# Layer-0 attention: mask addition of the transposed scores shared between the vector engine and the tensor engine

A Trainium2 kernel in raw Bass, reviewed for correctness before it was run.

## The reference

~~~python
import numpy as np
import jax
import jax.numpy as jnp
def _softmax(x, axis=-1):
    return jax.nn.softmax(x, axis=axis)
def _gelu(x):
    return jax.nn.gelu(x, approximate=True)
def _silu(x):
    return jax.nn.silu(x)
def _sigmoid(x):
    return jax.nn.sigmoid(x)
def _layernorm(x, axis=-1, eps=1e-05):
    m = jnp.mean(x, axis=axis, keepdims=True)
    v = jnp.var(x, axis=axis, keepdims=True)
    return (x - m) / jnp.sqrt(v + eps)
def _scatter_add(tgt, idx, src, axis=0):
    return tgt.at[idx].add(src)
def _segment_sum(src, seg, n):
    return jax.ops.segment_sum(src, seg, n)
kernel_name = 'mk_flamingo_gated_d2_seqx_r4_26f819'
def setup_inputs(seed: int=0):
    np.random.seed(seed)
    _w = jnp.asarray
    def _rec_inputs():
        import jax
        import jax.numpy as jnp
        _rk = jax.random.key(seed)
        x = 7.22e-05 + 1 * jax.random.normal(jax.random.fold_in(_rk, 1), (16, 256, 256), jnp.float32)
        _lenS = 256 - jax.random.randint(jax.random.fold_in(_rk, 7), (16,), 0, max(1, 256 // 4) + 1, jnp.int32)
        _lenS2 = 256 - jax.random.randint(jax.random.fold_in(_rk, 8), (16,), 0, max(1, 256 // 4) + 1, jnp.int32)
        _ctx_1024P = jax.random.normal(jax.random.fold_in(_rk, 11), (16, 16, 256), jnp.float32)
        _ctx_1024c = jax.random.dirichlet(jax.random.fold_in(_rk, 511), 0.3 * jnp.ones((16,), jnp.float32), (16, 256))
        _ctx_1024t = jnp.einsum('bsk,bkd->bsd', _ctx_1024c, _ctx_1024P)
        _ctx_1024t = _ctx_1024t * jax.lax.rsqrt(jnp.mean(jnp.square(_ctx_1024t)) + 1e-12) * 0.953939
        ctx_1024 = 4.13588e-05 + 0.999923 * (_ctx_1024t + 0.3 * jax.random.normal(jax.random.fold_in(_rk, 611), (16, 256, 256), jnp.float32))
        _validS = jnp.arange(256)[None, :] < _lenS[:, None]
        _validS2 = jnp.arange(256)[None, :] < _lenS2[:, None]
        _causal = jnp.tril(jnp.ones((256, 256), dtype=bool))
        mask_SxS2_ff0 = jnp.where(jnp.ones((256, 256), dtype=bool), 0.0, -1000000000.0).astype(jnp.float32)
        mask_BxS2_bf0 = jnp.logical_not(jnp.ones((16, 256), dtype=bool))
        _g = jax.random.normal(jax.random.fold_in(_rk, 9001), (2, 2), jnp.float32)
        _g = jnp.sign(_g) * jnp.maximum(jnp.abs(_g), 1.0) + (_g == 0) * 1.0
        g_xattn = _g[0]
        g_ffn = _g[1]
        return (x, ctx_1024, mask_SxS2_ff0, mask_BxS2_bf0, g_xattn, g_ffn)
    x, ctx_1024, mask_SxS2_ff0, mask_BxS2_bf0, g_xattn, g_ffn = _rec_inputs()
    def _L0_xattn_setup():
        import jax, jax.numpy as jnp
        import numpy as np
        D_MODEL = 256
        NUM_HEADS = 16
        HEAD_DIM = D_MODEL // NUM_HEADS
        B, TQ, TK = (4, 512, 512)
        key = jax.random.key(seed)
        ks = jax.random.split(key, 6)
        s = 1.0 / np.sqrt(D_MODEL)
        return {'x_q': jax.random.normal(ks[0], (B, TQ, D_MODEL), dtype=jnp.float32), 'x_kv': jax.random.normal(ks[1], (B, TK, D_MODEL), dtype=jnp.float32), 'attn_mask': jnp.zeros((TQ, TK), dtype=jnp.float32), 'key_padding_mask': jnp.zeros((B, TK), dtype=bool), 'Wq': jax.random.normal(ks[2], (D_MODEL, D_MODEL), dtype=jnp.float32) * s, 'Wk': jax.random.normal(ks[3], (D_MODEL, D_MODEL), dtype=jnp.float32) * s, 'Wv': jax.random.normal(ks[4], (D_MODEL, D_MODEL), dtype=jnp.float32) * s, 'Wo': jax.random.normal(ks[5], (D_MODEL, D_MODEL), dtype=jnp.float32) * s}
    _L0_xattn_all = _L0_xattn_setup()
    _L0_xattn_in = {k: v for k, v in _L0_xattn_all.items() if k in ('Wq', 'Wk', 'Wv', 'Wo')}
    del _L0_xattn_all
    def _L0_ffn_setup():
        import jax, jax.numpy as jnp
        import numpy as np
        TOP_K = 2
        key = jax.random.key(seed)
        ks = jax.random.split(key, 5)
        B, S, D, I, E = (4, 128, 256, 1024, 8)
        x = jax.random.normal(ks[0], (B, S, D), dtype=jnp.float32)
        gate_w = jax.random.normal(ks[1], (E, D), dtype=jnp.float32) * 0.02
        w1 = jax.random.normal(ks[2], (E, I, D), dtype=jnp.float32) * 0.02
        w2 = jax.random.normal(ks[3], (E, D, I), dtype=jnp.float32) * 0.02
        w3 = jax.random.normal(ks[4], (E, I, D), dtype=jnp.float32) * 0.02
        return {'x': x, 'gate_w': gate_w, 'w1': w1, 'w2': w2, 'w3': w3}
    _L0_ffn_all = _L0_ffn_setup()
    _L0_ffn_in = {k: v for k, v in _L0_ffn_all.items() if k in ('gate_w', 'w1', 'w2', 'w3')}
    del _L0_ffn_all
    def _L1_xattn_setup():
        import jax, jax.numpy as jnp
        import numpy as np
        D_MODEL = 256
        N_HEADS = 16
        D_K = D_MODEL // N_HEADS
        key = jax.random.key(seed)
        ks = jax.random.split(key, 11)
        B, S = (2, 512)
        scale = 1.0 / np.sqrt(D_MODEL)
        return {'query': jax.random.normal(ks[0], (B, S, D_MODEL), jnp.float32), 'key': jax.random.normal(ks[1], (B, S, D_MODEL), jnp.float32), 'value': jax.random.normal(ks[2], (B, S, D_MODEL), jnp.float32), 'w_q': jax.random.normal(ks[3], (D_MODEL, D_MODEL), jnp.float32) * scale, 'b_q': jnp.zeros((D_MODEL,), jnp.float32), 'w_k': jax.random.normal(ks[4], (D_MODEL, D_MODEL), jnp.float32) * scale, 'b_k': jnp.zeros((D_MODEL,), jnp.float32), 'w_v': jax.random.normal(ks[5], (D_MODEL, D_MODEL), jnp.float32) * scale, 'b_v': jnp.zeros((D_MODEL,), jnp.float32), 'w_o': jax.random.normal(ks[6], (D_MODEL, D_MODEL), jnp.float32) * scale, 'b_o': jnp.zeros((D_MODEL,), jnp.float32)}
    _L1_xattn_all = _L1_xattn_setup()
    _L1_xattn_in = {k: v for k, v in _L1_xattn_all.items() if k in ('w_q', 'b_q', 'w_k', 'b_k', 'w_v', 'b_v', 'w_o', 'b_o')}
    del _L1_xattn_all
    def _L1_ffn_setup():
        import jax, jax.numpy as jnp
        import numpy as np
        HIDDEN = 256
        INNER = 1024
        def _weight_quant(w):
            scale = 1.0 / jnp.clip(jnp.mean(jnp.abs(w)), 1e-05)
            wq = jnp.clip(jnp.round(w * scale), -1.0, 1.0) / scale
            return w + jax.lax.stop_gradient(wq - w)
        def _act_quant(x):
            scale = 127.0 / jnp.clip(jnp.max(jnp.abs(x), axis=-1, keepdims=True), 1e-05)
            xq = jnp.clip(jnp.round(x * scale), -128.0, 127.0) / scale
            return x + jax.lax.stop_gradient(xq - x)
        def _bitlinear(x, w):
            return jnp.einsum('bsi,oi->bso', _act_quant(x), _weight_quant(w))
        key = jax.random.key(seed)
        k0, k1, k2, k3 = jax.random.split(key, 4)
        x = jax.random.normal(k0, (4, 512, HIDDEN), dtype=jnp.float32)
        w_gate = jax.random.normal(k1, (INNER, HIDDEN), dtype=jnp.float32) / np.sqrt(HIDDEN)
        w_up = jax.random.normal(k2, (INNER, HIDDEN), dtype=jnp.float32) / np.sqrt(HIDDEN)
        w_down = jax.random.normal(k3, (HIDDEN, INNER), dtype=jnp.float32) / np.sqrt(INNER)
        return {'x': x, 'w_gate': w_gate, 'w_up': w_up, 'w_down': w_down}
    _L1_ffn_all = _L1_ffn_setup()
    _L1_ffn_in = {k: v for k, v in _L1_ffn_all.items() if k in ('w_gate', 'w_up', 'w_down')}
    del _L1_ffn_all
    return {'x': x, 'ctx_1024': ctx_1024, 'mask_SxS2_ff0': mask_SxS2_ff0, 'mask_BxS2_bf0': mask_BxS2_bf0, 'g_xattn': g_xattn, 'g_ffn': g_ffn, 'L0_xattn_Wq': _L0_xattn_in['Wq'], 'L0_xattn_Wk': _L0_xattn_in['Wk'], 'L0_xattn_Wv': _L0_xattn_in['Wv'], 'L0_xattn_Wo': _L0_xattn_in['Wo'], 'L0_ffn_gate_w': _L0_ffn_in['gate_w'], 'L0_ffn_w1': _L0_ffn_in['w1'], 'L0_ffn_w2': _L0_ffn_in['w2'], 'L0_ffn_w3': _L0_ffn_in['w3'], 'L1_xattn_w_q': _L1_xattn_in['w_q'], 'L1_xattn_b_q': _L1_xattn_in['b_q'], 'L1_xattn_w_k': _L1_xattn_in['w_k'], 'L1_xattn_b_k': _L1_xattn_in['b_k'], 'L1_xattn_w_v': _L1_xattn_in['w_v'], 'L1_xattn_b_v': _L1_xattn_in['b_v'], 'L1_xattn_w_o': _L1_xattn_in['w_o'], 'L1_xattn_b_o': _L1_xattn_in['b_o'], 'L1_ffn_w_gate': _L1_ffn_in['w_gate'], 'L1_ffn_w_up': _L1_ffn_in['w_up'], 'L1_ffn_w_down': _L1_ffn_in['w_down']}
def reference(x, ctx_1024, mask_SxS2_ff0, mask_BxS2_bf0, g_xattn, g_ffn, L0_xattn_Wq, L0_xattn_Wk, L0_xattn_Wv, L0_xattn_Wo, L0_ffn_gate_w, L0_ffn_w1, L0_ffn_w2, L0_ffn_w3, L1_xattn_w_q, L1_xattn_b_q, L1_xattn_w_k, L1_xattn_b_k, L1_xattn_w_v, L1_xattn_b_v, L1_xattn_w_o, L1_xattn_b_o, L1_ffn_w_gate, L1_ffn_w_up, L1_ffn_w_down):
    import jax
    import jax.numpy as jnp
    def _L0_xattn_ref(x_q, x_kv, attn_mask, key_padding_mask, Wq, Wk, Wv, Wo):
        import jax, jax.numpy as jnp
        import numpy as np
        D_MODEL = 256
        NUM_HEADS = 16
        HEAD_DIM = D_MODEL // NUM_HEADS
        B, TQ, TK = (4, 512, 512)
        b, tq, d = x_q.shape
        tk = x_kv.shape[1]
        h, hd = (NUM_HEADS, HEAD_DIM)
        q = (x_q @ Wq.T).reshape(b, tq, h, hd).transpose(0, 2, 1, 3)
        k = (x_kv @ Wk.T).reshape(b, tk, h, hd).transpose(0, 2, 1, 3)
        v = (x_kv @ Wv.T).reshape(b, tk, h, hd).transpose(0, 2, 1, 3)
        scores = jnp.einsum('bhqd,bhkd->bhqk', q, k) / jnp.sqrt(jnp.float32(hd))
        scores = scores + attn_mask
        scores = jnp.where(key_padding_mask[:, None, None, :], -jnp.inf, scores)
        w = jax.nn.softmax(scores, axis=-1)
        out = jnp.einsum('bhqk,bhkd->bhqd', w, v)
        out = out.transpose(0, 2, 1, 3).reshape(b, tq, d)
        return out @ Wo.T
    def _L0_ffn_ref(x, gate_w, w1, w2, w3):
        import jax, jax.numpy as jnp
        import numpy as np
        TOP_K = 2
        bsz, seq, dim = x.shape
        xt = x.reshape(-1, dim)
        scores = jnp.einsum('td,ed->te', xt, gate_w)
        probs = jax.nn.softmax(scores, axis=-1)
        expert_weights, expert_indices = jax.lax.top_k(probs, TOP_K)
        expert_weights = expert_weights / expert_weights.sum(-1, keepdims=True)
        x1 = jax.nn.silu(jnp.einsum('ti,eoi->teo', xt, w1))
        x3 = jnp.einsum('ti,eoi->teo', xt, w3)
        expert_outs = jnp.einsum('teo,eio->tei', x1 * x3, w2)
        sel = jnp.take_along_axis(expert_outs, expert_indices[:, :, None], axis=1)
        out = jnp.einsum('tai,ta->ti', sel, expert_weights)
        return out.reshape(bsz, seq, dim)
    def _L1_xattn_ref(query, key, value, w_q, b_q, w_k, b_k, w_v, b_v, w_o, b_o):
        import jax, jax.numpy as jnp
        import numpy as np
        D_MODEL = 256
        N_HEADS = 16
        D_K = D_MODEL // N_HEADS
        B, S, _ = query.shape
        def proj(x, w, b):
            y = jnp.einsum('bsd,ed->bse', x, w) + b
            return y.reshape(B, -1, N_HEADS, D_K).transpose(0, 2, 1, 3)
        q = proj(query, w_q, b_q)
        k = proj(key, w_k, b_k)
        v = proj(value, w_v, b_v)
        scores = jnp.einsum('bhqd,bhkd->bhqk', q, k) / np.sqrt(D_K)
        attn = jax.nn.softmax(scores, axis=-1)
        out = jnp.einsum('bhqk,bhkd->bhqd', attn, v)
        out = out.transpose(0, 2, 1, 3).reshape(B, S, D_MODEL)
        out = jnp.einsum('bsd,ed->bse', out, w_o) + b_o
        return out
    def _L1_ffn_ref(x, w_gate, w_up, w_down):
        import jax, jax.numpy as jnp
        import numpy as np
        HIDDEN = 256
        INNER = 1024
        def _weight_quant(w):
            scale = 1.0 / jnp.clip(jnp.mean(jnp.abs(w)), 1e-05)
            wq = jnp.clip(jnp.round(w * scale), -1.0, 1.0) / scale
            return w + jax.lax.stop_gradient(wq - w)
        def _act_quant(x):
            scale = 127.0 / jnp.clip(jnp.max(jnp.abs(x), axis=-1, keepdims=True), 1e-05)
            xq = jnp.clip(jnp.round(x * scale), -128.0, 127.0) / scale
            return x + jax.lax.stop_gradient(xq - x)
        def _bitlinear(x, w):
            return jnp.einsum('bsi,oi->bso', _act_quant(x), _weight_quant(w))
        gate = jax.nn.silu(_bitlinear(x, w_gate))
        up = _bitlinear(x, w_up)
        return _bitlinear(gate * up, w_down)
    x = x + jnp.tanh(g_xattn[0]) * _L0_xattn_ref(_layernorm(x, axis=-1), ctx_1024, mask_SxS2_ff0, mask_BxS2_bf0, L0_xattn_Wq, L0_xattn_Wk, L0_xattn_Wv, L0_xattn_Wo)
    x = x + jnp.tanh(g_ffn[0]) * _L0_ffn_ref(_layernorm(x, axis=-1), L0_ffn_gate_w, L0_ffn_w1, L0_ffn_w2, L0_ffn_w3)
    x = x + jnp.tanh(g_xattn[1]) * _L1_xattn_ref(_layernorm(x, axis=-1), ctx_1024, ctx_1024, L1_xattn_w_q, L1_xattn_b_q, L1_xattn_w_k, L1_xattn_b_k, L1_xattn_w_v, L1_xattn_b_v, L1_xattn_w_o, L1_xattn_b_o)
    x = x + jnp.tanh(g_ffn[1]) * _L1_ffn_ref(_layernorm(x, axis=-1), L1_ffn_w_gate, L1_ffn_w_up, L1_ffn_w_down)
    return x
_drawn_inputs = setup_inputs
def setup_inputs(seed=0):
    import zlib
    import numpy as np
    out = dict(_drawn_inputs(seed))
    spreads = {'mask_SxS2_ff0': (0.0, 0.8),
     'g_ffn': (-1.0, 0.6),
     'L1_xattn_b_q': (0.0, 0.437),
     'L1_xattn_b_k': (0.0, 0.8),
     'L1_xattn_b_v': (0.0, 0.1),
     'L1_xattn_b_o': (0.0, 0.1)}
    factors = {'L0_ffn_gate_w': 4.083, 'L0_ffn_w1': 3.625, 'L0_ffn_w2': 3.589, 'L0_ffn_w3': 3.589}
    for name, (base, spread) in spreads.items():
        noise = np.random.default_rng([zlib.crc32(name.encode()), seed]).standard_normal(out[name].shape)
        drawn = base * np.exp(spread * noise) if base else spread * noise
        out[name] = jnp.asarray(drawn.astype(out[name].dtype))
    for name, factor in factors.items():
        out[name] = (out[name] * factor).astype(out[name].dtype)
    return out
~~~

## The kernel before

This version passed the check below.

Parts that the change does not touch are left out, as marked.

~~~python
from contextlib import ExitStack
import numpy as np
import concourse.bass as bass
from concourse import mybir
F32, F16, BF16 = mybir.dt.float32, mybir.dt.float16, mybir.dt.bfloat16
I32, U32, U8 = mybir.dt.int32, mybir.dt.uint32, mybir.dt.uint8
ACT = mybir.ActivationFunctionType
ALU = mybir.AluOpType
X = mybir.AxisListType.X
P = 128
B, S, D = 16, 256, 256
TOK = B * S
H, HD = 16, 16
PAIRS = H // 2
C2 = D // P
E, INNER = 8, 1024
NI = INNER // P
WSC = 64.0
LOGIT = 1.0 / (WSC * WSC * 4.0)
SHIFT = 256.0
MASKED = -30000.0
TILE = 256
REGION = TOK + TILE
NT = (2 * TOK + E * (TILE - 1)) // TILE
NTP = 40
DATA, KPM, SHA = 96, 96, 97
STACK = 99
RND = 12582912.0
EPS = 1e-5
class Misc:
    SECOND = ("M1", "XT", "K", "Q", "V", "M0", "RK")
# ... lines 32 to 59 left out
def build(nc, a, out):
    ctx = ExitStack()
    with ctx:
        def sb(name, shape, dt):
            return ctx.enter_context(nc.sbuf_tensor(name, shape, dt))
        def pb(name, shape, dt):
            return ctx.enter_context(nc.psum_tensor(name, shape, dt))
        def sem(name):
            return ctx.enter_context(nc.semaphore(name))
        def dram(name, shape, dt):
            return nc.dram_tensor(name, shape, dt).ap()
# ... lines 71 to 79 left out
        psU = pb("psU", [P, 512], F32)
        psM = pb("psM", [P, 512], F32)
        psM16 = psM[:, :].bitcast(F16)
        psH = psT[:, :, :, :].rearrange("p a b n -> p (a b) n")
        psN = psH[:, 3]
        id32 = sb("id32", [P, P], F32)
        id16 = sb("id16", [P, P], F16)
        idb = sb("idb", [P, P], BF16)
        idmask = sb("idmask", [P, P], F16)
        lower = sb("lower", [P, P], F16)
        ones16 = sb("ones16", [P, P], F16)
        aw = sb("aw", [P, 2, 2, 4, C2, D], F16)
        bqk = sb("bqk", [P, 2, C2], F32)
        bv = sb("bv", [P, D], F32)
        bo = sb("bo", [P, D], F32)
        zero = sb("zero", [P, D], F32)
        zero16 = sb("zero16", [P, 2, 2 * D], F16)
        gts = sb("gts", [P, 4], F32)
        tg = sb("tg", [P, 4], F32)
        tg64 = sb("tg64", [P, 4], F32)
        gate = sb("gate", [P, C2, E], F32)
        gatehl = sb("gatehl", [P, 2, C2, E], F16)
        maskf = sb("maskf", [P, C2, S], F32)
        maskh = sb("maskh", [P, C2, S], F16)
        maskT = sb("maskT", [P, C2, S], F32)
        maxmask = sb("maxmask", [P, C2], F32)
        kpm8 = sb("kpm8", [B, S], U8)
        kpmh = sb("kpmh", [B, S], F16)
        kconst = sb("kconst", [2, 2, PAIRS * S], F16)
        qs = sb("qs", [P, 3, PAIRS, S], F16)
        ks = sb("ks", [P, 3, 2, PAIRS, S], F16)
        vv = sb("vv", [P, 3, C2, H, 32], F32)
        mx = sb("mx", [P, 2, C2, 8], F32)
        mt = sb("mt", [8, 2, S], F16)
        lnst = sb("lnst", [P, C2, 6], F32)
        lnmv = sb("lnmv", [P, C2, 2], F32)
        lnrs = sb("lnrs", [P, 2, C2], F32)
        l2st = sb("l2st", [P, C2, 6], F32)
        l2mv = sb("l2mv", [P, C2, 2], F32)
        l2rs = sb("l2rs", [P, 2, C2], F32)
        mhalf = sb("mhalf", [P, C2], F32)
        rden = sb("rden", [P, C2, H], F32)
        w8 = sb("w8", [P, E], F32)
        sc = sb("sc", [P, 2, C2, E], F32)
        eqm = sb("eqm", [P, C2, E], F32)
        top = sb("top", [P, 2, C2], F32)
        wmax = sb("wmax", [P, C2], F32)
# ... lines 127 to 133 left out
        OH = sb("OH", [P, B, 2 * C2 * E], F32)
        ROW = sb("ROW", [P, B, 2 * C2], F32)
        TOP = sb("TOP", [P, B, 2 * C2], F32)
        WAB = sb("WAB", [P, 2, B * C2], F32)
        POS = sb("POS", [P, B, 2 * C2], U32)
# ... lines 139 to 315 left out
        RF_TDIF = 4 + 1 + E + 4 + 2 + 1 + 2 * (E - 1) + 1 + 2 + 1
        RT = 18
        xh, xl = xhl[:, 0], xhl[:, 1]
        with nc.Block() as block:
# ... lines 320 to 336 left out
            def _(pool):
# ... lines 338 to 351 left out
                pool.affine_select(out=kconst[:], in_=kconst[:], compare_op=ALU.not_equal, fill=SHIFT, base=0,
                                   pattern=[[-1, 2], [0, PAIRS * S]], channel_multiplier=1)
                pool.iota(w8[:], [[-1, E]], base=E, channel_multiplier=0, allow_small_or_imprecise_dtypes=True)
                pool.iota(runb[:], [[REGION, E]], base=0, channel_multiplier=0, allow_small_or_imprecise_dtypes=True)
                pool.memset(mhalf[:], -0.5)
                pool.memset(zero[:], 0.0)
                pool.memset(zero16[:], 0.0).then_inc(s_const, 1)
                pool.memset(ks[:, :, :, :, :], 0.0).then_inc(s_const, 1)
                pool.wait_ge(s_const, 2)
                pool.memset(qs[KPM:KPM + 1, :, :, :], 1.0 / LOGIT).then_inc(s_const, 1)
                pool.wait_ge(s_const, 3)
                pool.memset(vv[:, :, :, :, HD + 1:32], 0.0)
# ... lines 364 to 374 left out
            @block.vector
            def _(dve):
                dve.wait_ge(s_set, 7 * 16)
                dve.tensor_reduce(maxmask[:], maskf[:], X, ALU.max).then_inc(s_dset, 1)
                dve.wait_ge(s_dset, 1)
                for c in range(C2):
                    dve.tensor_scalar(maskf[:, c], maskf[:, c], maxmask[:, c:c + 1], MASKED, ALU.subtract, ALU.max).then_inc(s_dset, 1)
                dve.wait_ge(s_dset, 3)
                dve.tensor_copy(maskh[:], maskf[:]).then_inc(s_dset, 1)
                dve.tensor_scalar(kpmh[:], kpm8[:], MASKED, None, ALU.mult).then_inc(s_kpm, 1)
                dve.tensor_scalar(bqk[:], bqk[:], WSC, None, ALU.mult)
                dve.wait_ge(s_tg, 1)
                dve.tensor_scalar(bo[:], bo[:], tg[:, 2:3], None, ALU.mult)
                dve.wait_ge(s_wh, 1)
                dve.scalar_tensor_tensor(out=gatehl[:, 1], in0=gate[:], scalar=WSC, in1=gatehl[:, 0], op0=ALU.mult, op1=ALU.subtract)
                for l in range(2):
                    dve.wait_ge(s_wh, l + 2)
                    dve.scalar_tensor_tensor(out=aw[:, l, 1].rearrange("p w c n -> p (w c n)"), in0=wld[:, l, :], scalar=WSC,
                                             in1=aw[:, l, 0].rearrange("p w c n -> p (w c n)"), op0=ALU.mult, op1=ALU.subtract)
                dve.wait_ge(s_maskt, 1)
                dve.tensor_scalar(maskT[:], psM[:, :].rearrange("p (c n) -> p c n", c=C2), 1.0 / LOGIT, None, ALU.mult)
            @block.tensor
            def _(pe):
                pe.wait_ge(s_const, 1)
                pe.wait_ge(s_dset, 3)
                for kc in range(C2):
                    for qc in range(C2):
                        last = pe.transpose(psM[:, kc * S + qc * P:kc * S + (qc + 1) * P], maskf[:, qc, kc * P:(kc + 1) * P], id32[:])
                last.then_inc(s_maskt, 1)
        def attention(L):
            misc = Misc(L, 0 if L == 0 else Misc(0, 0).end)
            xsrc, xres, xdst = (a["x"], a["x"], x1_d) if L == 0 else (x1_d, x2_d, x3_d)
            FULL = (misc.first_full, misc.last_full)
            LAST = B + 3 if L == 0 else B + 2
            def batch_rows(d, b):
                return d[bass.ds(b * S, S)].rearrange("(c p) d -> p c d", p=P)
            def valid(i, lag):
                return not isinstance(i, int) or 0 <= i - lag < B
            def iterations(eng, body):
                for i in range(-2, FULL[0]):
                    body(i, i % 3, i // 3)
                with eng.Fori(0, (FULL[1] - FULL[0] + 1) // 3) as j:
                    for k in range(FULL[0], FULL[0] + 3):
                        body(j * 3 + k, k % 3, j + k // 3)
                for i in range(FULL[1] + 1, LAST):
                    body(i, i % 3, i // 3)
            def landed(r, q):
                slot, turn = (r + 2) % 3, (r + 2) // 3
                before = L * len(range(slot, B, 3))
                return q * 16 + 16 * (turn + before + 1)
            def splits(i, lag=0):
                return L == 0 and (not isinstance(i, int) or 2 <= i - lag < 2 + 3 * E // 2)
            def bank(name):
                return psN if name in Misc.SECOND else psM[:, :]
            def head_slot(r, s):
                return (r + 2 + s) % 3
            SPLIT_STEPS = (3, 5, 7, 8, 11, 12, 13, 14)
            def piece(d, m):
                return d[bass.ds(m, 1)].rearrange("o p n -> (o p) n")
            def n(i, lag=0):
                return i + (L * B - lag)
            with nc.Block() as block:
                @block.sync
                def _(sp):
                    def load(i, slot):
                        if valid(i, 3):
                            sp.wait_ge(s_xn, 2 * n(i, 3) + 2)
                            apart(sp)
                            sp.wait_ge(s_cl, n(i, 3) + 1)
                            sp.wait_ge(s_ch, n(i, 3) + 1)
                        sp.dma_start(xin[:, slot], batch_rows(xsrc, i)).then_inc(s_x[slot], 16)
                        sp.dma_start(cin[:, slot], a["ctx"][bass.ds(i, 1)].rearrange("o p c n -> (o p) c n")).then_inc(s_c[slot], 16)
                    def shift(b, slot, half):
                        sp.wait_ge(s_mt, 2 * n(b) + 1 + half)
                        sp.dma_start(qs[SHA:SHA + 2, slot, 4 * half:4 * half + 4].rearrange("p a t -> p (a t)"), mt[:, half]).then_inc(s_sh, 16)
                    def store_weight(i, k):
                        m = (i - 2) * 2 + k
                        sp.wait_ge(s_wsl, m + 1)
# ... lines 453 to 456 left out
                    def body(i, r, q):
                        one, two = (r + 2) % 3, (r + 1) % 3
                        if splits(i, 1):
                            store_weight(i - 1, 1)
                        if valid(i, 1):
                            shift(i - 1, one, 1)
                        if valid(i, -2):
                            load(i + 2, one)
                        if valid(i, 2):
                            if not isinstance(i, int) or i > 2:
# ... lines 467 to 471 left out
                        if valid(i, -1):
# ... lines 473 to 493 left out
                            for k, l in ((0, 0), (1, 1), (2, 0)):
                                sp.dma_start(qs[32 * k:32 * k + 32, two].rearrange("p a t -> p (a t)"), qhl[:, l]).then_inc(s_qst, 16)
                            if L == 1:
                                sp.wait_ge(s_x2, 16 * b + 16)
# ... lines 498 to 514 left out
                def _(pool):
                    def low_weight(i, k):
                        pool.wait_ge(s_wsh, (i - 2) * 4 + 2 * k + 2)
                        pool.tensor_tensor(wsp[:, k, 1], wst[:, k], wsp[:, k, 0], ALU.subtract).then_inc(s_wsl, 1)
                    def body(i, r, q):
                        one, two = (r + 2) % 3, (r + 1) % 3
# ... lines 521 to 546 left out
                        if L == 1 and valid(i, -2):
                            b = i + 2
                            pool.wait_ge(s_x[one], landed(r, q))
                            pool.wait_ge(s_ga, 64 * b + 64)
                            apart(pool)
# ... lines 552 to 554 left out
                            for k in range(2):
                                pool.wait_ge(s_mix, 4 * b + 2 + k)
                                apart(pool)
                                pool.tensor_tensor(xin[:, one], xin[:, one], ga[:, k], ALU.add).then_inc(s_mix, 1)
                        if valid(i, -2):
                            pool.wait_ge(s_ch, n(i, -2) + 1)
                            pool.wait_ge(s_c[one], landed(r, q))
                            pool.tensor_tensor(chl[:, 1], cin[:, one], chl[:, 0], ALU.subtract).then_inc(s_cl, 1)
                        if L == 0 and valid(i, 3):
                            b = i - 3
# ... lines 565 to 577 left out
                        if L == 0 and valid(i, 2):
                            b = i - 2
                            pool.wait_ge(s_xrh, b + 1)
                            pool.tensor_tensor(xr[:, two, :, D:2 * D], xn1[:], xr[:, two, :, 0:D], ALU.subtract).then_inc(s_xrl, 1)
                    iterations(pool, body)
                @block.scalar
                def _(act):
                    def body(i, r, q):
                        one, two = (r + 2) % 3, (r + 1) % 3
                        for s in range(16):
# ... lines 588 to 597 left out
                            if s == 12 and valid(i, -2):
                                act.wait_ge(s_c[one], landed(r, q))
                                if not isinstance(i, int) or i > -2:
                                    act.wait_ge(s_md, misc.before(i, "V") + 1)
                                act.activation(chl[:, 0], cin[:, one], ACT.Copy).then_inc(s_ch, 1)
                            if s == 2 and valid(i, -1):
                                act.wait_ge(s_md, misc.before(i, "XT") + 1)
                                act.activation(xh, psN.rearrange("p (c n) -> p c n", c=C2), ACT.Copy).then_inc(s_xh, 1)
                            for name, step, dst, done, copied, w in (("Q", 6, qhl, s_qh, s_qst, 48), ("K", 4, khl, s_kh, s_kst, 128)):
                                if s == step and valid(i, -1):
# ... lines 608 to 610 left out
                                    if L == 0:
                                        act.activation(dst[:, 0], bank(name), ACT.Copy).then_inc(done, 1)
                                    else:
                                        for g in range(C2):
                                            last = act.activation(dst[:, 0, g * S:(g + 1) * S], bank(name)[:, g * S:(g + 1) * S], ACT.Identity,
                                                                  bias=bqk[:, int(name == "K"), g:g + 1])
                                        last.then_inc(done, 1)
                            if s in SPLIT_STEPS and splits(i):
                                k, part_, half = np.unravel_index(SPLIT_STEPS.index(s), (2, 2, 2))
                                cut = slice(1024 * half, 1024 * half + 1024)
                                if part_ == 0:
                                    if half == 0:
                                        act.wait_ge(s_wld[k], 16 * (i - 1))
                                    act.activation(wst[:, k, cut], wst[:, k, cut], ACT.Copy, scale=WSC).then_inc(s_wss, 1)
                                else:
                                    act.wait_ge(s_wss, (i - 2) * 4 + int(2 * k + half + 1))
                                    if half == 0 and (not isinstance(i, int) or i > 2):
                                        act.wait_ge(s_wst[k], 16 * (i - 2))
                                    act.activation(wsp[:, k, 0, cut], wst[:, k, cut], ACT.Copy).then_inc(s_wsh, 1)
                            if s == 9 and valid(i, 2):
                                act.wait_ge(s_md, misc.before(i, "OT") + 1)
                                act.activation(ohl[:, 0], psM[:, :].rearrange("p (c n) -> p c n", c=C2), ACT.Copy).then_inc(s_oh, 1)
                            if L == 0 and s == 15 and valid(i, 2):
                                b = i - 2
                                act.wait_ge(s_xn1, 2 * b + 2)
                                act.activation(xr[:, two, :, 0:D], xn1[:], ACT.Copy).then_inc(s_xrh, 1)
                            if L == 0 and s == 1 and valid(i, 3):
                                act.wait_ge(s_md, misc.before(i, "GT") + 1)
                                act.activation(xg[:].rearrange("p k n -> p (k n)"), psM16, ACT.Copy).then_inc(s_xg, 1)
                    def maxima(i, b, half):
                        act.wait_ge(s_md, misc.before(i, f"M{half}") + 1)
                        if not isinstance(b, int) or n(b) > 0:
                            act.wait_ge(s_sh, 32 * n(b) - 16 + 16 * half)
                        act.activation(mt[:, half], bank(f"M{half}")[0:8, 0:S], ACT.Copy, scale=-1.0 / SHIFT).then_inc(s_mt, 1)
                    def exp(b, s, slot):
                        p = s // 2
                        if L == 0:
                            act.wait_ge(s_add, 16 * b + s + 1)
                            act.activation(pt[:, p % 4, s % 2], pt[:, p % 4, s % 2], ACT.Exp, scale=LOGIT).then_inc(s_exp, 1)
                        else:
                            act.wait_ge(s_t, 16 * n(b) + s + 1)
                            if s % 2 == 0:
                                act.wait_ge(s_pv, 4 * n(b) + p // 2 - 1)
                            act.activation(pt[:, p % 4, s % 2], psH[:, slot], ACT.Exp, scale=LOGIT).then_inc(s_exp, 1)
                    def u_out(b, half):
                        act.wait_ge(s_pv, 4 * n(b) + 2 * half + 2)
                        if half == 0 and (not isinstance(b, int) or b > 0):
                            act.wait_ge(s_o, 2 * n(b))
                        act.activation(uu[:, half], psU[:, :], ACT.Copy).then_inc(s_u, 1)
                    iterations(act, body)
                @block.vector
                def _(dve):
                    def stats(src, st, mv, done, m):
                        for c in range(C2):
                            dve.bn_stats(st[:, c], src[:, c]).then_inc(done, 1)
                        for c in range(C2):
                            dve.wait_ge(done, 4 * m + c + 1)
                            apart(dve)
                            dve.bn_aggr(mv[:, c], st[:, c]).then_inc(done, 1)
                    def body(i, r, q):
                        one, two = (r + 2) % 3, (r + 1) % 3
                        b = i + 1
                        for s in range(16):
                            if valid(i, 0):
                                half, col = s // 8, (s % 2) * 4 + (s % 8) // 2
                                dve.wait_ge(s_s, 16 * n(i) + s + 1)
                                if s % 8 == 0 and (not isinstance(i, int) or i > 0):
                                    dve.wait_ge(s_mt, 2 * n(i) - 1 + half)
                                dve.tensor_reduce(mx[:, half, :, col], psS[:, s % 2].rearrange("p (c n) -> p c n", c=C2), X, ALU.max).then_inc(s_mx, 1)
                            if L == 0 and 4 <= s < 11 and valid(i, 3):
                                choose(i, i - 3, 2 * (s - 4))
                            if L == 0 and valid(i, 1):
                                p = s // 2
                                dve.wait_ge(s_t, 16 * (i - 1) + s + 1)
                                if s % 2 == 0 and (not isinstance(i, int) or 4 * (i - 1) + p // 2 > 1):
                                    dve.wait_ge(s_pv, 4 * (i - 1) + p // 2 - 1)
                                dve.tensor_tensor(pt[:, p % 4, s % 2], psH[:, head_slot(r, s)], maskT[:].rearrange("p c n -> p (c n)"), ALU.add).then_inc(s_add, 1)
                            if L == 0 and 4 <= s < 10 and valid(i, 3):
                                choose(i, i - 3, 2 * (s - 4) + 1)
                            if s == 14 and valid(i, -2):
                                dve.wait_ge(s_x[one], landed(r, q))
                                if L == 1:
                                    dve.wait_ge(s_mix, 4 * i + 12)
                                stats(xin[:, one], lnst, lnmv, s_ln, n(i, -2))
                            if s == 1 and valid(i, -1):
                                dve.wait_ge(s_rs, n(b) + 1)
                                for c in range(C2):
                                    dve.tensor_scalar(xn[:, c], xin[:, two, c], lnmv[:, c, 0:1], lnrs[:, 1, c:c + 1], ALU.subtract, ALU.mult).then_inc(s_xn, 1)
                            if s == 13 and L == 0 and valid(i, 3):
                                rows_of(i, i - 3)
                            if s == 3 and valid(i, -1):
                                dve.wait_ge(s_xh, n(b) + 1)
                                dve.tensor_tensor(xl, psN.rearrange("p (c n) -> p c n", c=C2), xh, ALU.subtract).then_inc(s_xl, 1)
                            for qc in range(2):
                                if s == 6 + 2 * qc and valid(i, 2):
                                    dve.wait_ge(s_md, misc.before(i, f"UT{qc}") + 1)
                                    heads = psM[:, :].rearrange("p (h k) -> p h k", k=32)
                                    dve.reciprocal(rden[:, qc], heads[:, :, HD]).then_inc(s_rd, 1)
                                    dve.wait_ge(s_rd, 2 * n(i, 2) + qc + 1)
# ... lines 710 to 712 left out
                            for name, step, dst, done, high in (("Q", 7, qhl, s_ql, s_qh), ("K", 5, khl, s_kl, s_kh)):
                                if s == step and valid(i, -1):
                                    dve.wait_ge(high, n(b) + 1)
                                    if L == 0:
                                        dve.tensor_tensor(dst[:, 1], bank(name), dst[:, 0], ALU.subtract).then_inc(done, 1)
                                    else:
                                        for g in range(C2):
                                            last = dve.scalar_tensor_tensor(out=dst[:, 1, g * S:(g + 1) * S], in0=bank(name)[:, g * S:(g + 1) * S],
                                                                            scalar=bqk[:, int(name == "K"), g:g + 1],
                                                                            in1=dst[:, 0, g * S:(g + 1) * S], op0=ALU.add, op1=ALU.subtract)
                                        last.then_inc(done, 1)
                            if s == 10 and valid(i, 2):
                                dve.wait_ge(s_oh, n(i, 2) + 1)
                                dve.tensor_tensor(ohl[:, 1], psM[:, :].rearrange("p (c n) -> p c n", c=C2), ohl[:, 0], ALU.subtract).then_inc(s_ol, 1)
                            if s == 9 and valid(i, -1):
                                dve.wait_ge(s_md, misc.before(i, "V") + 1)
# ... lines 729 to 747 left out
                            if s == 14 and L == 0 and valid(i, 2):
# ... lines 749 to 751 left out
                                for c in range(C2):
                                    dve.tensor_scalar(xn1[:, c], xo[:, c], l2mv[:, c, 0:1], l2rs[:, 1, c:c + 1], ALU.subtract, ALU.mult).then_inc(s_xn1, 1)
                    def choose(i, b, k):
                        wide = [P, C2, E]
# ... lines 756 to 797 left out
                def _(pe):
# ... lines 799 to 816 left out
                    def pv(b, g, slot):
                        pe.wait_ge(s_exp, 16 * n(b) + 4 * g + 4)
                        pe.wait_ge(s_v, n(b) + 1)
                        if g % 2 == 0 and (not isinstance(b, int) or n(b) > 0 or g > 0):
# ... lines 821 to 826 left out
                        last.then_inc(s_pv, 1)
                    def body(i, r, q):
                        one, two = (r + 2) % 3, (r + 1) % 3
                        b = i + 1
                        for s in range(16):
                            h, p = s, s // 2
                            if valid(i, 0):
                                if s == 0:
                                    pe.wait_ge(s_qst, 48 * n(i) + 48)
                                    pe.wait_ge(s_kst, 128 * n(i) + 128)
                                if not isinstance(i, int) or 16 * n(i) + s > 1:
                                    pe.wait_ge(s_mx, 16 * n(i) + s - 1)
                                if L == 0:
                                    pe.matmul(psS[:, s % 2], idmask[:], maskh[:].rearrange("p c n -> p (c n)"), start=True, stop=False, skip_group_check=True)
                                for qc in range(C2):
                                    last = pe.matmul(psS[:, s % 2, qc * S:(qc + 1) * S], qs[0:SHA, r, p, qc * P:(qc + 1) * P], ks[0:SHA, r, s % 2, p],
                                                     start=(L == 1), stop=True, skip_group_check=True)
                                last.then_inc(s_s, 1)
                            if valid(i, 1):
                                if s % 8 == 0:
                                    pe.wait_ge(s_sh, 32 * n(i, 1) + 16 + 16 * (s // 8))
                                if L == 0:
                                    if not isinstance(i, int) or 16 * (i - 1) + s > 2:
                                        pe.wait_ge(s_add, 16 * (i - 1) + s - 2)
                                elif not isinstance(i, int) or 16 * (i - 1) + s > 2:
                                    pe.wait_ge(s_exp, 16 * n(i, 1) + s - 2)
                                for kc in range(C2):
                                    last = pe.matmul(psH[:, head_slot(r, s), kc * S:(kc + 1) * S], ks[0:STACK, one, s % 2, p, kc * P:(kc + 1) * P],
                                                     qs[0:STACK, one, p], start=True, stop=True)
                                last.then_inc(s_t, 1)
                            if s == 1 and valid(i, 2):
                                pv(i - 2, 3, two)
                            if s in (5, 9, 13) and valid(i, 1):
                                pv(i - 1, s // 4 - 1, one)
                            name = misc.steps.get(s)
                            if name is None or not valid(i, misc.lag[name]):
                                continue
                            free(i, name)
                            if name in ("M0", "M1"):
                                half, m = int(name[1]), i - misc.lag[name]
                                pe.wait_ge(s_mx, 16 * n(m) + 8 * half + 8)
                                for qc in range(C2):
                                    last = pe.transpose(bank(name)[0:8, qc * P:(qc + 1) * P], mx[:, half, qc], id32[:])
                            elif name == "XT":
                                pe.wait_ge(s_xn, 2 * n(b) + 2)
                                for c in range(C2):
                                    for t in range(C2):
                                        last = pe.transpose(psN[:, c * S + t * P:c * S + (t + 1) * P], xn[:, t, c * P:(c + 1) * P], id32[:])
                            elif name == "Q":
                                pe.wait_ge(s_xl, n(b) + 1)
                                for g in range(C2):
                                    last = proj(psN[:, g * S:(g + 1) * S], lambda l, c: aw[:, L, l, 0, c, g * P:(g + 1) * P], lambda l, c: xhl[:, l, c])
                            elif name == "K":
                                pe.wait_ge(s_cl, n(b) + 1)
                                for g in range(C2):
                                    last = proj(psN[:, g * S:(g + 1) * S], lambda l, c: aw[:, L, l, 1, c, g * P:(g + 1) * P], lambda l, c: chl[:, l, c])
                            elif name == "V":
                                for t in range(C2):
                                    last = proj(psN[:, t * S:(t + 1) * S], lambda l, c: chl[:, l, c, t * P:(t + 1) * P], lambda l, c: aw[:, L, l, 2, c])
                            elif name in ("UT0", "UT1"):
                                qc = int(name[2])
                                pe.wait_ge(s_u, 2 * n(i, 2) + 2)
                                for g in range(4):
                                    last = pe.transpose(psM[:, g * P:(g + 1) * P], uu[:, g // 2, (g % 2) * S + qc * P:(g % 2) * S + (qc + 1) * P], id32[:])
                            elif name == "OT":
                                pe.wait_ge(s_o, 2 * n(i, 2) + 2)
                                for c in range(C2):
                                    for t in range(C2):
                                        last = pe.transpose(psM[:, c * S + t * P:c * S + (t + 1) * P], oo[:, t, c * P:(c + 1) * P], id32[:])
                            elif name == "WO":
                                pe.wait_ge(s_ol, n(i, 2) + 1)
                                for t in range(C2):
# ... lines 899 to 920 left out
        with nc.Block() as block:
# ... lines 922 to 924 left out
            def _(sp):
# ... lines 926 to 932 left out
                def weights(t, slot, js):
                    e3 = sp.value_load(eidt[0:1, bass.ds(t, 1)], min_val=0, max_val=3 * E - 3)
                    for j in js:
                        sp.dma_start(big[:, slot, j].rearrange("p l n -> p (l n)"), ws_d[bass.ds(e3 + j, 1)].rearrange("o p n -> (o p) n")).then_inc((s_w2 if j == 2 else s_w13)[slot], 16)
                def tile(t, slot, more=True):
                    if more:
                        sp.wait_ge(s_xtp, t + 1)
# ... lines 940 to 963 left out
            def _(pool):
                pool.iota(tt[:], [[1, NT]], base=0, channel_multiplier=0, allow_small_or_imprecise_dtypes=True).then_inc(s_tt, 1)
                for k in range(3):
                    if k:
# ... lines 968 to 970 left out
            def _(dve):
# ... lines 972 to 1016 left out
                def turned(t, slot):
                    dve.wait_ge(s_xtp, t + 1)
                    dve.tensor_copy(mxt[:, slot].rearrange("p k n -> p (k n)"), psM16).then_inc(s_xt, 1)
                def tile(t, slot, weight=False, last=False):
                    for p in range(4):
                        if weight and p == 1:
# ... lines 1023 to 1028 left out
                        dve.tensor_tensor(hhl[:, slot, 1, 2 * p:2 * p + 2].rearrange("p c n -> p (c n)"), hb[:, p % 2],
                                          hhl[:, slot, 0, 2 * p:2 * p + 2].rearrange("p c n -> p (c n)"), ALU.subtract).then_inc(s_hl, 1)
                        if weight and p > 1:
                            ternary(t, p - 2)
                def magnitudes(k):
                    dve.wait_ge(s_fw, 16 * k + 16)
                    dve.tensor_reduce(fabs[:, k:k + 1], fst[:], X, ALU.add, apply_absolute_value=True).then_inc(s_fa, 1)
                def ternary(k, half):
                    f = [3 * half]
# ... lines 1038 to 1059 left out
            def _(act):
                act.wait_ge(s_rf, RF_TDIF)
                act.activation(tdif[:], tdif[:], ACT.Exp).then_inc(s_te, 1)
                def tile(t, slot, first=False):
                    for p in range(4):
                        act.wait_ge(s_h, 4 * t + p + 1)
# ... lines 1066 to 1092 left out
            def _(pe):
# ... lines 1094 to 1136 left out
                def w2turn(t):
                    return 16 * (t // 2 + 1) if isinstance(t, int) else w2v[0]
                def tile(t, slot, weight=False, last=False):
                    first_products(t, slot, 0)
                    if not isinstance(t, int) or t > 0:
# ... lines 1142 to 1144 left out
                    if weight:
                        pe.wait_ge(s_fa, t + 1)
                        pe.matmul(psU[:, t:t + 1], ones32[:], fabs[:, t:t + 1], start=True, stop=True).then_inc(s_fr, 1)
                    if not last:
                        turned(t + 1, 1 - slot)
# ... lines 1150 to 1163 left out
        with nc.Block() as block:
# ... lines 1165 to 1177 left out
            NU = TOK // P
# ... lines 1179 to 1223 left out
            def _(pool):
                def front(s, j, off):
# ... lines 1226 to 1232 left out
                    apart(pool)
                    pool.tensor_scalar(xnf[:], xf[:, (s + off) % 4], fmv[:, 0:1], frs[:, 1:2], ALU.subtract, ALU.mult).then_inc(s_xnf, 1)
                    pool.wait_ge(s_f1, F1 * v + 4)
                    if not static(j) or s + off > 0:
                        pool.wait_ge(s_q1t, v)
                    apart(pool)
                    pool.tensor_scalar(q1[:], q1f[:], RND, None, ALU.subtract).then_inc(s_q1, 1)
                front(0, 0, 0)
                front(1, 0, 0)
# ... lines 1242 to 1266 left out
            def _(dve):
# ... lines 1268 to 1313 left out
                def body(s, j):
# ... lines 1315 to 1329 left out
                    dve.wait_ge(s_q2a, u + 1)
                    dve.tensor_scalar(q2[:, s % 2], hbf[:], RND, None, ALU.subtract).then_inc(s_q2, 1)
                    if some(s, j, 3):
                        moments(s, j, 3)
# ... lines 1334 to 1397 left out
_OUTS = [((B, S, D), "float32")]
# ... lines 1399 to 1423 left out
def kernel(**inputs):
# ... lines 1425 to 1428 left out
    for name, x in lay_out(inputs).items():
        arrays[f"in_{name}"] = np.ascontiguousarray(x)
        aps[name] = nc.dram_tensor(f"in_{name}", x.shape, mybir.dt.from_np(x.dtype), kind="ExternalInput").ap()
    out = nc.dram_tensor("out_0", (TOK, D), F32, kind="ExternalOutput").ap()
# ... lines 1433 to 1436 left out
~~~

## The change

In layer 0 the vector engine added the transposed mask to every head's scores before the exponential. This version leaves the even heads there. For the odd heads, two extra matmuls with `idmask` put the mask into PSUM as an f16 high part plus an f16 remainder, the score matmuls accumulate on top, and the scalar engine takes the exponential straight from PSUM, as layer 1 already does. The aim is to relieve the vector engine, with the semaphore counts adapted to the alternating consumers.

~~~diff
--- before.py
+++ after.py
@@ -101,8 +101,9 @@
         gatehl = sb("gatehl", [P, 2, C2, E], F16)
         maskf = sb("maskf", [P, C2, S], F32)
         maskh = sb("maskh", [P, C2, S], F16)
         maskT = sb("maskT", [P, C2, S], F32)
+        maskThl = sb("maskThl", [P, 2, C2, S], F16)
         maxmask = sb("maxmask", [P, C2], F32)
         kpm8 = sb("kpm8", [B, S], U8)
         kpmh = sb("kpmh", [B, S], F16)
         kconst = sb("kconst", [2, 2, PAIRS * S], F16)
@@ -392,8 +393,11 @@
                     dve.scalar_tensor_tensor(out=aw[:, l, 1].rearrange("p w c n -> p (w c n)"), in0=wld[:, l, :], scalar=WSC,
                                              in1=aw[:, l, 0].rearrange("p w c n -> p (w c n)"), op0=ALU.mult, op1=ALU.subtract)
                 dve.wait_ge(s_maskt, 1)
                 dve.tensor_scalar(maskT[:], psM[:, :].rearrange("p (c n) -> p c n", c=C2), 1.0 / LOGIT, None, ALU.mult)
+                dve.tensor_copy(maskThl[:, 0], psM[:, :].rearrange("p (c n) -> p c n", c=C2)).then_inc(s_dset, 1)
+                dve.wait_ge(s_dset, 5)
+                dve.tensor_tensor(maskThl[:, 1], psM[:, :].rearrange("p (c n) -> p c n", c=C2), maskThl[:, 0], ALU.subtract)
             @block.tensor
             def _(pe):
                 pe.wait_ge(s_const, 1)
                 pe.wait_ge(s_dset, 3)
@@ -427,8 +431,10 @@
             def bank(name):
                 return psN if name in Misc.SECOND else psM[:, :]
             def head_slot(r, s):
                 return (r + 2 + s) % 3
+            def by_dve(s):
+                return L == 0 and s % 2 == 0
             SPLIT_STEPS = (3, 5, 7, 8, 11, 12, 13, 14)
             def piece(d, m):
                 return d[bass.ds(m, 1)].rearrange("o p n -> (o p) n")
             def n(i, lag=0):
@@ -643,14 +649,14 @@
                             act.wait_ge(s_sh, 32 * n(b) - 16 + 16 * half)
                         act.activation(mt[:, half], bank(f"M{half}")[0:8, 0:S], ACT.Copy, scale=-1.0 / SHIFT).then_inc(s_mt, 1)
                     def exp(b, s, slot):
                         p = s // 2
-                        if L == 0:
-                            act.wait_ge(s_add, 16 * b + s + 1)
+                        if by_dve(s):
+                            act.wait_ge(s_add, 8 * b + p + 1)
                             act.activation(pt[:, p % 4, s % 2], pt[:, p % 4, s % 2], ACT.Exp, scale=LOGIT).then_inc(s_exp, 1)
                         else:
                             act.wait_ge(s_t, 16 * n(b) + s + 1)
-                            if s % 2 == 0:
+                            if s % 2 == 0 or L == 1:
                                 act.wait_ge(s_pv, 4 * n(b) + p // 2 - 1)
                             act.activation(pt[:, p % 4, s % 2], psH[:, slot], ACT.Exp, scale=LOGIT).then_inc(s_exp, 1)
                     def u_out(b, half):
                         act.wait_ge(s_pv, 4 * n(b) + 2 * half + 2)
@@ -678,12 +684,12 @@
                                     dve.wait_ge(s_mt, 2 * n(i) - 1 + half)
                                 dve.tensor_reduce(mx[:, half, :, col], psS[:, s % 2].rearrange("p (c n) -> p c n", c=C2), X, ALU.max).then_inc(s_mx, 1)
                             if L == 0 and 4 <= s < 11 and valid(i, 3):
                                 choose(i, i - 3, 2 * (s - 4))
-                            if L == 0 and valid(i, 1):
+                            if by_dve(s) and valid(i, 1):
                                 p = s // 2
                                 dve.wait_ge(s_t, 16 * (i - 1) + s + 1)
-                                if s % 2 == 0 and (not isinstance(i, int) or 4 * (i - 1) + p // 2 > 1):
+                                if (not isinstance(i, int) or 4 * (i - 1) + p // 2 > 1):
                                     dve.wait_ge(s_pv, 4 * (i - 1) + p // 2 - 1)
                                 dve.tensor_tensor(pt[:, p % 4, s % 2], psH[:, head_slot(r, s)], maskT[:].rearrange("p c n -> p (c n)"), ALU.add).then_inc(s_add, 1)
                             if L == 0 and 4 <= s < 10 and valid(i, 3):
                                 choose(i, i - 3, 2 * (s - 4) + 1)
@@ -844,16 +850,21 @@
                                 last.then_inc(s_s, 1)
                             if valid(i, 1):
                                 if s % 8 == 0:
                                     pe.wait_ge(s_sh, 32 * n(i, 1) + 16 + 16 * (s // 8))
-                                if L == 0:
-                                    if not isinstance(i, int) or 16 * (i - 1) + s > 2:
-                                        pe.wait_ge(s_add, 16 * (i - 1) + s - 2)
-                                elif not isinstance(i, int) or 16 * (i - 1) + s > 2:
-                                    pe.wait_ge(s_exp, 16 * n(i, 1) + s - 2)
+                                if not isinstance(i, int) or 16 * (i - 1) + s > 2:
+                                    if by_dve((s - 3) % 16):
+                                        pe.wait_ge(s_add, 8 * (i - 1) + (s - 3) // 2 + 1)
+                                    else:
+                                        pe.wait_ge(s_exp, 16 * n(i, 1) + s - 2)
+                                add_mask = L == 0 and not by_dve(s)
+                                if add_mask:
+                                    for l in range(2):
+                                        pe.matmul(psH[:, head_slot(r, s)], idmask[:], maskThl[:, l].rearrange("p c n -> p (c n)"), start=(l == 0), stop=False,
+                                                  skip_group_check=True)
                                 for kc in range(C2):
                                     last = pe.matmul(psH[:, head_slot(r, s), kc * S:(kc + 1) * S], ks[0:STACK, one, s % 2, p, kc * P:(kc + 1) * P],
-                                                     qs[0:STACK, one, p], start=True, stop=True)
+                                                     qs[0:STACK, one, p], start=not add_mask, stop=True, skip_group_check=True)
                                 last.then_inc(s_t, 1)
                             if s == 1 and valid(i, 2):
                                 pv(i - 2, 3, two)
                             if s in (5, 9, 13) and valid(i, 1):
~~~

## The check

The check is the build for the chip, then a run in the instruction-level simulator with its race detector on. The run must end, and the outputs must be finite and agree with the reference within bounds. The ways it can end:

A. it passes
B. a data race: two accesses to the same memory (SBUF, PSUM or DRAM) that nothing orders, a PSUM bank conflict among them
C. a semaphore race: a wait that different increments can meet, or an increment or clear that is not ordered with a wait and can change what the wait sees
D. deadlock or hang: instructions wait on each other for ever, whether the build finds the cycle, the simulator stops, or the run times out
E. NaN or inf turns up in an output or on the way
F. wrong values: finite, but they differ from the reference by more than the check allows
G. a read of memory that was never written or still holds another tile's data, or an access out of bounds
H. the build refuses the kernel: no space, an operand or instruction that the hardware rules do not allow, or a check of the builder such as low-precision accumulation
I. the chip stops the program with an error

## The review, before the run

**Score banks `psH` (most risk).** Head g = 16(i-1)+s uses slot g mod 3, since `head_slot` is (i+2+s)%3. Before writing, the PE must know that head g-3 was consumed. Its parity is opposite to that of s.
- Odd s: the earlier head is even, so DVE consumed it. The wait is `8 * (i - 1) + (s - 3) // 2 + 1`. At i=1, s=3 that is 1, the add of head 0. At i=2, s=1 it is 8-1+1 = 8, all even heads of batch 0, ending with head 14. At s=15 it is 8(i-1)+7, head 12. All exact.
- Even s: ACT consumed head g-3. The wait `16 * n(i, 1) + s - 2` equals g-2 exps, which includes g-3. At i=2, s=0 it is 14, that is exps 0 to 13.
- The mask matmuls stand after these waits, so they are covered too.
- The first three heads skip the wait, as before.

**`s_add`.** DVE now increments it 8 times per batch. ACT waits for `8 * b + p + 1`, which is the add of head 2p. No visible waiter keeps the old count of 16.

**`pt` reuse.** Group g's `pv` frees pairs 2g and 2g+1. DVE waits for `4 * (i - 1) + p // 2 - 1` before each even head.
- ACT's odd heads in layer 0 have no `s_pv` wait: `s % 2 == 0 or L == 1` is false there.
- The order still holds. `pv` precedes DVE's add of the same pair, which increments `s_add`. ACT waits on that for the even head, then runs the odd head next in its own order.
- In layer 1 the extra odd-head wait repeats a value already met.

**`s_exp` and `pv`.** ACT still increments once per head, in order, so `16 * n(b) + 4 * g + 4` keeps its meaning. Layer 0 still totals 256, so layer 1's offset of 16·B holds.

**Deadlock.** The PE gains waits on exp(s-3) at even steps.
- `pv` at steps 5, 9 and 13 already demands exps 3, 7 and 11. The genuinely earlier demands are exp 1 at step 4, exp 5 at step 8, exp 9 at step 12 and exp 13 at the next step 0.
- A cycle could come from an ACT action before such an exp that waits on a misc product the PE makes three or more steps later. Visible consumers such as GT at 1, XT at 2, K at 4, Q at 6 and OT at 9 match their producers' order.
- Layer 1 already runs with these PE waits on ACT.
- The ACT exp call and the misc schedule are hidden, so this is the least closed place.

**PSUM accumulation.** The first mask matmul covers all 512 columns with `start=(l == 0)`. The second accumulates, and both kc halves use `start=not add_mask`, which is False. No later start clears the bank inside the group. Even heads keep start=True per half, which is harmless because each half is a single matmul. The trailing `skip_group_check=True` matches the existing `psS` pattern.

**Mask values and layout.** `psM` holds [key, kc, query], the layout of `psH`. Both parts are unscaled, and `idmask` supplies 1/LOGIT = 16384, as for `maskh` in `psS`; 16384 fits f16. High plus remainder leaves about 2^-22 relative error, far below what matters after the LOGIT scale. -30000 is exact in f16.

**Setup.** `s_dset` reaches 1, 3, 4, then 5 with the new copy, and the remainder waits for 5. That subtract has one PSUM input, which is allowed. The last write carries no increment, but the block ends there, as for `maskT` and `aw`. PE's read of `maskThl` comes in a later block.

**Banks and space.** ACT, DVE and PE touch different `psH` slots, one 2 KiB bank each, so no bank is shared at one time. `maskThl` costs 2 KiB per partition. The full SBUF total is not visible, so a small risk of running out remains.

Least trust: the new PE waits on `s_exp` against the hidden ACT order, then SBUF room.

A 0.88, B 0.03, C 0.01, D 0.03, E 0.005, F 0.015, G 0.005, H 0.02, I 0.005

Forecast: A.

## The result

The version passed the check.

## Which parts matter

Each of these was run through the same check:

- the change without its part at lines 396 to 396 (from `@block.tensor`) of the kernel before: read memory that it had not written, or went out of bounds ("RuntimeError: Attempt to read data for sbuf tensor maskThl (id: 26) accessed memory that's uninitialized")
- the change without its part at lines 647 to 648 (from `if L == 0:`) of the kernel before: deadlocked ("DeadlockException: Deadlock detected! / simulate(): machine quiescent with 18 timeline(s) still parked — deadlock: /   core 0 I-1160: parked on SemWait { wait: SyncWait { sync_type: semaphore, id: 139, ant_name: Some("s_add"), wait_mode: sem_ge_imm, wait_value: Some(3), wait_reg: None }, receive_overhead_ns: 8 }")
- the change without its part at lines 682 to 855 (from `if L == 0 and valid(i, 1):`) of the kernel before: failed with a data race ("PsumBankConflict: PSUM bank conflict (core 0): Activation READ(psT) and the earlier DVE READ(psT) both use PSUM bank 3, partitions 0-31, and nothing orders them: the earlier instruction is DVE instruction #59 and engine Activation is only synchronized with DVE instructions through #57. Two engines may not access one 2048-byte PSUM bank within the same 32-partition quadrant at the same time, reads included and whether or not their bytes overlap (here partitions 0-127 on DVE and 0-127 on Activation): the bank is one single-ported RAM per partition and the ")

## Why

The version passed. What holds it up is that each layer-0 head has one engine that reads its transposed scores out of `psH`, and every count on that path matches that split.

**One reader per head.** DVE now adds only when `by_dve(s) and valid(i, 1)`, so it reads the score slots of `psH` for even heads. In the lines shown, ACT reads those slots only in the other branch of `exp`. The run that kept the changed `exp` but left out the DVE and PE part supports this. DVE then read all 16 heads while ACT already read the odd ones from PSUM, and the check reported `PsumBankConflict`, an ACT read and a DVE read of `psT` in bank 3.

**The slot returns to PE by the right semaphore.** A slot comes back three heads later, so its previous reader has the opposite parity.
- For odd s the wait is `8 * (i - 1) + (s - 3) // 2 + 1` on `s_add`. At i=2, s=1 it is 8, all adds of batch 0.
- For even s it is `16 * n(i, 1) + s - 2` on `s_exp`. At i=2, s=0 it is 14, which includes head 13.

The mask matmuls stand after this wait. Placing them before it would let PE write a bank still being read (not run).

**The ACT count.** `s_add` grows by 8 per batch, and ACT waits for `8 * b + p + 1`. With the old branch, which makes all 16 heads wait on `s_add` for `16 * b + s + 1`, the run deadlocked, parked on `s_add` at 3.
- With the old formula, 3 is ACT's wait for head 2 of batch 0. PE's own wait for 3, at step 7, comes after `pv` at step 5, which needs four exps; by then the old formula would have required `s_add` at 4.
- The third increment is DVE's add of head 4, at step 4 of trip i=1. In DVE order it follows step 3's `dve.wait_ge(s_xh, n(b) + 1)`. ACT makes that increment at its step 2, and the place of the `exp` call relative to it is left out. So ACT before `xh`, DVE behind `xh`, is a likely cycle but not a proven one.
- Past that point there would be a certain one. Head 3 would need `s_add` at 4, the add of head 6. PE writes head 6 after `pv` at step 5, which waits for four exps, head 3's among them.

**`pt` reuse.** ACT's odd heads have no `s_pv` wait in layer 0. DVE waits on `s_pv` before the even add of the same pair, ACT waits for that add, and the odd exp follows in ACT order.

**Accumulation.** The first mask matmul covers all 512 columns with `start=(l == 0)`, and the score halves use `start=not add_mask`. The PSUM page of the Trainium skill says that a starting matmul overwrites its outputs. Leaving `start=True` on the halves would therefore drop the mask from the odd heads (not run).

**Setup.** The run without the setup lines failed on an uninitialized read of `maskThl`, so these lines are its only source. Inside them, `dve.wait_ge(s_dset, 5)` stands between writing the high part and subtracting it. The counts are 1, 3, 4, 5. The VectorE page reports stale data when one DVE op reads what the op just before it wrote with no semaphore between them.

**Not settled.** The runs do not isolate the f16 remainder, the `start` flags or the `s_dset` wait. Nor do they show why the run with the old ACT branch did not first complain of `pt` for head 1, which DVE no longer writes.

## On a chip

No run shown measures time, so the relief of the vector engine, against two more 512-column matmuls per odd head, is open. The ScalarE page of the Trainium skill measures `exp` on trn2 at up to 165 ULP for inputs in [1,2), and nothing shown compares a chip's output with the reference here. That the bank guards carry over rests on the code's semaphores, which the race detector accepted.

## The review in hindsight

The forecast was right. The deciding step was "the earlier head is even, so DVE consumed it", followed by numbers at the batch edges (i=2 with s=0 and s=1, and s=15), where an off-by-one would show. The next was tracing `pt` for ACT's odd heads through DVE's `s_pv` wait and ACT's own order instead of taking the missing wait for a race.

The deadlock part rightly separated waits that `pv` already imposed from the earlier ones (exps 1, 5, 9 and 13). It marked the hidden ACT order as its least closed place, and the pass closes that.

One argument was loose: "ACT, DVE and PE touch different `psH` slots, one 2 KiB bank each, so no bank is shared at one time." Slots do return every three heads. What protects them is that each head has one reader of `psH` and that `s_t`, `s_add` and `s_exp` order the successive users. The run without the DVE and PE part, where DVE still read every head, collided, ACT and DVE reading one bank. The review's wait arithmetic supports the right conclusion, but this sentence does not.

## What to carry to other kernels

When work on a PSUM bank is divided between two engines, check that each item has one reader or that a semaphore orders its readers, and that the writer waits on the semaphore of whoever read the bank last, with numbers at the batch edges. Both sides of the split must change together: a stale second reader gave a bank conflict here. When a producer increments less often, recompute every wait on that semaphore, since here the old branch with its old count was enough to deadlock. A new operand also needs its setup: the run without it stopped on an uninitialized read.
